# A change to a kernel

A Trainium2 kernel in Tile. Each change is traced through the code before it is run; then its result is given, and at the end why.

## The inputs

From the reference program:

~~~python
kernel_name = 'mk_seq_postln_d1_jaxref_r4_7253f3'
~~~

The reference program's inputs, by name, type and shape:

~~~text
L0_attn_x: float32 [8, 1024, 256]
L0_attn_Wq: float32 [256, 256]
L0_attn_bq: float32 [256]
L0_attn_Wk: float32 [256, 256]
L0_attn_bk: float32 [256]
L0_attn_Wv: float32 [256, 256]
L0_attn_bv: float32 [256]
L0_attn_Wo: float32 [256, 256]
L0_attn_bo: float32 [256]
L0_attn_ln_g: float32 [256]
L0_attn_ln_b: float32 [256]
L0_ffn_ln1_g: float32 [256]
L0_ffn_ln1_b: float32 [256]
L0_ffn_w1: float32 [1024, 256]
L0_ffn_b1: float32 [1024]
L0_ffn_ln2_g: float32 [1024]
L0_ffn_ln2_b: float32 [1024]
L0_ffn_w2: float32 [256, 1024]
L0_ffn_b2: float32 [256]
~~~

## The kernel

This version passes the check below.

~~~python
from contextlib import ExitStack
import concourse.bass as bass
import concourse.tile as tile
from concourse import mybir
from concourse.masks import make_identity
from concourse._compat import with_exitstack
F32 = mybir.dt.float32
I32 = mybir.dt.int32
F32R = mybir.dt.float32r
AF = mybir.ActivationFunctionType
ALU = mybir.AluOpType
AX = mybir.AxisListType
P = 128
EPS = 1e-5
ROUND = 12582912.0
RSQRT_SEED = float(0x5F3759DF)
@with_exitstack
def attn_ffn_postln_kernel(
    ctx: ExitStack,
    tc: tile.TileContext,
    x: bass.AP,
    wqkv: bass.AP,
    wo: bass.AP,
    w1: bass.AP,
    w2: bass.AP,
    rows: bass.AP,
    cols: bass.AP,
    out: bass.AP,
):
    nc = tc.nc
    B, N, C = x.shape
    HID = w1.shape[1]
    D = 16
    H = C // D
    KC = C // P
    HC = HID // P
    NT = N // P
    G = 4
    NB = NT // G
    TB = G * P
    const = ctx.enter_context(tc.tile_pool(name="const", bufs=1))
    xpool = ctx.enter_context(tc.tile_pool(name="xpool", bufs=1))
    small = ctx.enter_context(tc.tile_pool(name="small", bufs=4))
    big = ctx.enter_context(tc.tile_pool(name="big", bufs=1))
    ps = ctx.enter_context(tc.tile_pool(name="ps", bufs=2, space=bass.MemoryType.PSUM))
    wqkv_sb = const.tile([P, KC, 3 * C], F32, name="wqkv_sb")
    wo_sb = const.tile([P, KC, C], F32, name="wo_sb")
    t1 = const.tile([P, KC, HID], F32R, name="t1")
    t2 = const.tile([P, HC, C], F32R, name="t2")
    rows_sb = const.tile([P, 3, C], F32, name="rows_sb")
    cols_sb = const.tile([P, cols.shape[1]], F32, name="cols_sb")
    xs = [xpool.tile([P, NT, C], F32, tag=f"x{b}", name=f"x{b}") for b in range(B)]
    x0 = x[0].rearrange("(p t) c -> p t c", p=P)
    w3 = wqkv.rearrange("(k p) o -> p k o", p=P)
    bkv = const.tile([P, 2 * KC], F32, name="bkv")
    nc.sync.dma_start(xs[0][:, 0:G, :], x0[:, 0:G, :])
    nc.scalar.dma_start(wqkv_sb[:, :, C : 2 * C], w3[:, :, C : 2 * C])
    with nc.allow_non_contiguous_dma("two vectors of 256"):
        nc.gpsimd.dma_start(bkv, rows[C : 3 * C].rearrange("(i p) -> p i", p=P))
    nc.scalar.dma_start(wqkv_sb[:, :, 0:C], w3[:, :, 0:C])
    nc.gpsimd.dma_start(rows_sb[:, 0, :], rows[0:C].partition_broadcast(P))
    nc.sync.dma_start(xs[0][:, G:NT, :], x0[:, G:NT, :])
    nc.scalar.dma_start(cols_sb, cols)
    nc.scalar.dma_start(wo_sb, wo.rearrange("(k p) o -> p k o", p=P))
    nc.scalar.dma_start(wqkv_sb[:, :, 2 * C :], w3[:, :, 2 * C :])
    nc.gpsimd.dma_start(
        rows_sb[:, 1:3, :].rearrange("p a c -> p (a c)"),
        rows[3 * C : 5 * C].partition_broadcast(P),
    )
    for b in range(1, B):
        nc.sync.dma_start(xs[b], x[b].rearrange("(p t) c -> p t c", p=P))
    bq_b, bo_b, b2_b = rows_sb[:, 0, :], rows_sb[:, 1, :], rows_sb[:, 2, :]
    ln_g, ln_b = cols_sb[:, 0:2], cols_sb[:, 2:4]
    ln1_g, ln1_b = cols_sb[:, 4:6], cols_sb[:, 6:8]
    ln2_g, ln2_b = cols_sb[:, 8:16], cols_sb[:, 16:24]
    ident = const.tile([P, P], F32, name="ident")
    make_identity(nc, ident)
    ones = const.tile([P, P], F32, name="ones")
    nc.vector.memset(ones, 1.0)
    mask = const.tile([P, P], F32, name="mask")
    nc.gpsimd.memset(mask, 1.0)
    mask3 = mask.rearrange("p (h d) -> p h d", d=D)
    nc.gpsimd.affine_select(
        out=mask3, in_=mask3, compare_op=ALU.is_ge, fill=0.0, base=0,
        pattern=[[-D, P // D], [0, D]], channel_multiplier=1,
    )
    nc.gpsimd.affine_select(
        out=mask3, in_=mask3, compare_op=ALU.is_ge, fill=0.0, base=D - 1,
        pattern=[[D, P // D], [0, D]], channel_multiplier=-1,
    )
    def finish_all(steps):
        while True:
            try:
                next(steps)
            except StopIteration as end:
                return end.value
    def rsqrt(v, name):
        n = v.shape[1]
        y = small.tile([P, 2 * NT], F32, tag="ny", name=f"ny_{name}")[:, :n]
        t = small.tile([P, 2 * NT], F32, tag="nt", name=f"nt_{name}")[:, :n]
        yi = y.bitcast(I32)
        nc.vector.tensor_scalar(yi, v.bitcast(I32), 1, None, ALU.logical_shift_right)
        yield
        nc.vector.tensor_scalar(yi, yi, -1.0, RSQRT_SEED, ALU.mult, ALU.add)
        for step in range(3):
            yield
            nc.vector.tensor_tensor(t, y, y, ALU.mult)
            yield
            nc.vector.scalar_tensor_tensor(t, t, -0.5, v, ALU.mult, ALU.mult)
            yield
            nc.vector.scalar_tensor_tensor(y, t, 1.5, y, ALU.add, ALU.mult)
        return y
    gs1 = const.tile([P, KC], F32, name="gs1")
    inv2 = const.tile([P, 1], F32, name="inv2")
    brow = const.tile([P, HID], F32R, name="brow")
    ones_r = const.tile([P, P], F32R, name="ones_r")
    g2sum = const.tile([P, C], F32, name="g2sum")
    bout = const.tile([P, C], F32, name="bout")
    nc.vector.memset(ones_r.bitcast(F32), 1.0)
    def quantise(w, t_sb, inv, name):
        t_all = t_sb.rearrange("p a b -> p (a b)")
        n = t_all.shape[1]
        o = min(w.shape[1], 512)
        def pieces(what):
            for k in range(w.shape[0] // P):
                for c in range(0, w.shape[1], o):
                    piece = big.tile([P, TB], F32, tag="hA", bufs=4, name=f"{what}_{name}_{k}_{c}")
                    nc.sync.dma_start(piece[:, :o], w[k * P : (k + 1) * P, c : c + o])
                    yield k * w.shape[1] + c, piece[:, :o]
        def ahead(it):
            last = next(it)
            for piece in it:
                yield last
                last = piece
            yield last
        part = small.tile([P, 8], F32, tag="part", name=f"part_{name}")
        for i, piece in ahead(pieces("wm")):
            yield
            nc.vector.tensor_reduce(
                part[:, i // o : i // o + 1], piece, AX.X, ALU.add, apply_absolute_value=True
            )
        yield
        one = small.tile([P, 1], F32, tag="one", name=f"one_{name}")
        nc.vector.tensor_reduce(one, part[:, : n // o], AX.X, ALU.add)
        yield
        total = ps.tile([P, TB], F32, tag="tp", bufs=2, name=f"total_{name}")
        nc.tensor.matmul(total[:, 0:1], ones, one, start=True, stop=True)
        mean = small.tile([P, 1], F32, tag="mean", name=f"mean_{name}")
        nc.vector.tensor_scalar(mean, total[:, 0:1], 1.0 / (P * n), 1e-5, ALU.mult, ALU.max)
        scale = small.tile([P, 1], F32, tag="scale", name=f"scale_{name}")
        nc.vector.reciprocal(scale, mean)
        nc.vector.reciprocal(inv, scale)
        for i, piece in ahead(pieces("wq")):
            yield
            nc.vector.tensor_scalar(piece, piece, scale, 1.0, ALU.mult, ALU.min)
            nc.vector.tensor_scalar(piece, piece, -1.0, ROUND, ALU.max, ALU.add)
            nc.vector.tensor_scalar(t_all[:, i : i + o], piece, ROUND, None, ALU.subtract)
    def spread(made, cols, vec, name):
        if not made:
            made.append(big.tile([P, HC, P], F32, tag="h0", bufs=2, name=f"col_{name}"))
        for j in cols:
            nc.vector.tensor_scalar(made[0][:, j, :], ones, vec[:, j : j + 1], None, ALU.mult)
        return made[0]
    def prepare1():
        inv1 = const.tile([P, 1], F32, name="inv1")
        yield from quantise(w1, t1, inv1, "w1")
        nc.vector.tensor_scalar(gs1, ln1_g, inv1, None, ALU.mult)
        sel = const.tile([P, 1], F32, name="sel")
        nc.vector.tensor_tensor(sel, ident[:, 0:1], ident[:, 1:2], ALU.subtract)
        for j in range(0, HID, 512):
            yield
            b1_b = big.tile([P, TB], F32, tag="hA", bufs=4, name=f"b1_{j}")
            nc.sync.dma_start(
                b1_b, rows[5 * C + j : 5 * C + j + TB].partition_broadcast(P)
            )
            col = spread([], range(KC), ln1_b, f"1_{j}")
            yield
            pb = ps.tile([P, TB], F32, tag="tp", bufs=2, name=f"pb_{j}")
            for k in range(KC):
                nc.tensor.matmul(
                    pb, col[:, k, :], t1[:, k, j : j + 512].bitcast(F32),
                    start=(k == 0), stop=(k == KC - 1),
                )
            full = b1_b
            nc.vector.scalar_tensor_tensor(full, pb, inv1, b1_b, ALU.mult, ALU.add)
            yield
            hi = big.tile([P, TB], F32R, tag="hA", bufs=4, name=f"hi_{j}")
            nc.vector.tensor_copy(hi, full)
            nc.vector.tensor_scalar(full, full, ident[:, 1:2], None, ALU.mult)
            nc.vector.scalar_tensor_tensor(
                brow[:, j : j + 512], hi.bitcast(F32), sel, full, ALU.mult, ALU.add
            )
    def prepare2():
        yield from quantise(w2, t2, inv2, "w2")
        for i, vec in enumerate((ln2_g, ln2_b)):
            made = []
            for j in range(0, HC, 2):
                yield
                col = spread(made, (j, j + 1), vec, f"2_{i}")
            yield
            pg = ps.tile([P, TB], F32, tag="tp", bufs=2, name=f"ps2_{i}")
            for j in range(HC):
                nc.tensor.matmul(
                    pg[:, 0:C], col[:, j, :], t2[:, j, :].bitcast(F32),
                    start=(j == 0), stop=(j == HC - 1),
                )
            if i == 0:
                nc.vector.tensor_copy(g2sum, pg[:, 0:C])
            else:
                nc.vector.scalar_tensor_tensor(bout, pg[:, 0:C], inv2, b2_b, ALU.mult, ALU.add)
    rs2_all = const.tile([P, B * NT], F32, name="rs2_all")
    wo_c = const.tile([P, KC, C], F32, name="wo_c")
    crow = const.tile([P, C], F32, name="crow")
    def prepare0():
        yield
        col = spread([], range(KC), ln_b, "0")
        pc = ps.tile([P, TB], F32, tag="tp", bufs=2, name="ps_crow")
        for k in range(KC):
            nc.tensor.matmul(
                pc[:, 0:C], col[:, k, :], wo_sb[:, k, :], start=(k == 0), stop=(k == KC - 1)
            )
        nc.vector.tensor_tensor(crow, pc[:, 0:C], bo_b, ALU.add)
        yield
        pm = ps.tile([P, TB], F32, tag="tp", bufs=2, name="ps_mean")
        for k in range(KC):
            nc.vector.tensor_scalar(
                wo_c[:, k, :], wo_sb[:, k, :], ln_g[:, k : k + 1], None, ALU.mult
            )
            nc.tensor.matmul(
                pm[:, 0:C], ones, wo_c[:, k, :], start=(k == 0), stop=(k == KC - 1)
            )
        for k in range(KC):
            nc.vector.scalar_tensor_tensor(
                wo_c[:, k, :], pm[:, 0:C], -1.0 / C, wo_c[:, k, :], ALU.mult, ALU.add
            )
    order = ctx.enter_context(tc.manual_schedule())
    blocks = [(b, g) for b in range(B) for g in range(NB)]
    xT, q, qT, ekT, ek, pa = {}, {}, {}, {}, {}, {}
    mb, z, mx, a0, aT, sT, sm = {}, {}, {}, {}, {}, {}, {}
    ys, mvo = {}, {}
    def x_of(i):
        b, g = blocks[i]
        return xs[b][:, g * G : (g + 1) * G, :]
    def turned(dst, src, k, name):
        pt = ps.tile([P, TB], F32, tag="tp", bufs=2, name=name)
        for t in range(G):
            nc.tensor.transpose(pt[:, t * P : (t + 1) * P], src[:, t, k * P : (k + 1) * P], ident)
        nc.scalar.copy(dst, pt)
    def turn_x(i, k):
        if i >= len(blocks):
            return
        if k == 0:
            xT[i] = big.tile([P, KC, TB], F32, tag="xT", bufs=2, name=f"xT_{i}")
        turned(xT[i][:, k, :], x_of(i), k, f"ptx_{i}_{k}")
    def keys(i, c):
        b, g = blocks[i]
        if g == 0 and c == 0:
            mb[b] = small.tile([P, NB, KC], F32, tag="mb", name=f"mb_{b}")
            z[b] = small.tile([P, NB, KC], F32, tag="z", name=f"z_{b}")
        if c == 0:
            mx[i] = small.tile([P, KC], F32, tag="mx", name=f"mx_{i}")
            ekT[i] = []
        pk = ps.tile([P, TB], F32, tag="w", bufs=4, name=f"pk_{i}_{c}")
        for k in range(KC):
            nc.tensor.matmul(
                pk, wqkv_sb[:, k, C + c * P : C + (c + 1) * P], xT[i][:, k, :],
                start=(k == 0), stop=(k == KC - 1),
            )
        nc.vector.tensor_reduce(mx[i][:, c : c + 1], pk, AX.X, ALU.max)
        ekT[i].append(pk)
    def keys_exp(i):
        b, g = blocks[i]
        nb = small.tile([P, KC], F32, tag="nb", name=f"nb_{i}")
        nc.vector.tensor_tensor(mb[b][:, g, :], mx[i], bkv[:, 0:KC], ALU.add)
        more(1)
        nc.vector.tensor_tensor(nb, bkv[:, 0:KC], mb[b][:, g, :], ALU.subtract)
        dst = big.tile([P, KC, TB], F32, tag="ekT", name=f"ekT_{i}")
        for c in range(KC):
            nc.scalar.activation(
                dst[:, c, :], ekT[i][c], AF.Exp, bias=nb[:, c : c + 1],
                accum_out=z[b][:, g, c : c + 1],
            )
        ekT[i] = dst
    def turn_keys(i, t):
        if t == 0:
            ek[i] = big.tile([P, G, C], F32, tag="ek", name=f"ek_{i}")
        pt = ps.tile([P, TB], F32, tag="tp", bufs=2, name=f"pte_{i}_{t}")
        for n in range(2):
            for c in range(KC):
                nc.tensor.transpose(
                    pt[:, (n * KC + c) * P : (n * KC + c + 1) * P],
                    ekT[i][:, c, (t + n) * P : (t + n + 1) * P], ident,
                )
        nc.scalar.copy(ek[i][:, t : t + 2, :].rearrange("p t c -> p (t c)"), pt)
    def queries(i, t):
        if t == 0:
            q[i] = big.tile([P, G, C], F32, tag="q", bufs=2, name=f"q_{i}")
        pq = ps.tile([P, 2, C], F32, tag="w", bufs=4, name=f"pq_{i}_{t}")
        for n in range(2):
            for k in range(KC):
                nc.tensor.matmul(
                    pq[:, n, :], xT[i][:, k, (t + n) * P : (t + n + 1) * P],
                    wqkv_sb[:, k, 0:C], start=(k == 0), stop=(k == KC - 1),
                )
        nc.vector.tensor_tensor(
            q[i][:, t : t + 2, :], pq, bq_b.unsqueeze(1).to_broadcast([P, 2, C]), ALU.add
        )
    def heads(i):
        return q[i].rearrange("p t (h d) -> p (t h) d", d=D)
    def queries_max(i):
        qm = small.tile([P, G * H], F32, tag="qm", bufs=2, name=f"qm_{i}")
        nc.vector.tensor_reduce(qm, heads(i), AX.X, ALU.max)
        nc.gpsimd.tensor_tensor(
            heads(i), heads(i), qm.unsqueeze(2).to_broadcast([P, G * H, D]), ALU.subtract
        )
    def queries_exp(i):
        nc.scalar.activation(heads(i), heads(i), AF.Exp)
    def queries_sum(i):
        rq = small.tile([P, G * H], F32, tag="rq", bufs=2, name=f"rq_{i}")
        nc.vector.tensor_reduce(rq, heads(i), AX.X, ALU.add)
        more(1)
        nc.vector.reciprocal(rq, rq)
        nc.gpsimd.tensor_tensor(
            heads(i), heads(i), rq.unsqueeze(2).to_broadcast([P, G * H, D]), ALU.mult
        )
    def turn_queries(i, k):
        if not 0 <= i < len(blocks):
            return
        if k == 0:
            qT[i] = big.tile([P, KC, TB], F32, tag="qT", bufs=3, name=f"qT_{i}")
        turned(qT[i][:, k, :], q[i], k, f"ptq_{i}_{k}")
    def keys_x(i, c):
        if c == 0:
            pa[i] = ps.tile([P, KC, C], F32, tag="w", bufs=4, name=f"pa_{i}")
        for t in range(G):
            nc.tensor.matmul(
                pa[i][:, c, :], ek[i][:, t, c * P : (c + 1) * P], x_of(i)[:, t, :],
                start=(t == 0), stop=(t == G - 1),
            )
    def blocks_sum(b):
        m = small.tile([P, KC], F32, tag="m", name=f"m_{b}")
        nc.vector.tensor_tensor(m, mb[b][:, 0, :], mb[b][:, 1, :], ALU.max)
        e = small.tile([P, NB, KC], F32, tag="e", name=f"e_{b}")
        more(1)
        nc.vector.tensor_tensor(
            e, mb[b], m.unsqueeze(1).to_broadcast([P, NB, KC]), ALU.subtract
        )
        nc.scalar.activation(e, e, AF.Exp)
        return e, m
    def blocks_scale(b, e, m):
        nc.vector.tensor_tensor(z[b], z[b], e, ALU.mult)
        more(1)
        nc.vector.tensor_tensor(m, z[b][:, 0, :], z[b][:, 1, :], ALU.add)
        more(1)
        nc.vector.reciprocal(m, m)
        more(1)
        nc.vector.tensor_tensor(e, e, m.unsqueeze(1).to_broadcast([P, NB, KC]), ALU.mult)
        for c in range(KC):
            nc.scalar.activation(
                a0[b][:, c, :], a0[b][:, c, :], AF.Copy, scale=e[:, 0, c : c + 1]
            )
    def blocks_add(b, e):
        for c in range(KC):
            nc.vector.scalar_tensor_tensor(
                a0[b][:, c, :], pa[2 * b + 1][:, c, :], e[:, 1, c : c + 1], a0[b][:, c, :],
                ALU.mult, ALU.add,
            )
    def state_turn(b):
        pt = ps.tile([P, TB], F32, tag="tp", bufs=2, name=f"pta_{b}")
        for k in range(KC):
            for c in range(KC):
                nc.tensor.transpose(
                    pt[:, (k * KC + c) * P : (k * KC + c + 1) * P],
                    a0[b][:, c, k * P : (k + 1) * P], ident,
                )
        aT[b] = big.tile([P, KC, C], F32, tag="aT", name=f"aT_{b}")
        nc.scalar.copy(aT[b].rearrange("p k c -> p (k c)"), pt)
    def state_values(b):
        pst = ps.tile([P, TB], F32, tag="tp", bufs=2, name=f"pst_{b}")
        sT[b] = big.tile([P, KC, P], F32, tag="sT", name=f"sT_{b}")
        for c in range(KC):
            for k in range(KC):
                nc.tensor.matmul(
                    pst[:, c * P : (c + 1) * P],
                    wqkv_sb[:, k, 2 * C + c * P : 2 * C + (c + 1) * P],
                    aT[b][:, k, c * P : (c + 1) * P], start=(k == 0), stop=(k == KC - 1),
                )
        for c in range(KC):
            nc.vector.scalar_tensor_tensor(
                sT[b][:, c, :], pst[:, c * P : (c + 1) * P], bkv[:, KC + c : KC + c + 1],
                mask, ALU.add, ALU.mult,
            )
    def state_out(b, c):
        if c == 0:
            sm[b] = big.tile([P, KC, P + C], F32, tag="sm", name=f"sm_{b}")
        pm = ps.tile([P, TB], F32, tag="tp", bufs=2, name=f"psm_{b}_{c}")
        s0, m0 = (0, P) if c == 0 else (C, 0)
        nc.tensor.transpose(pm[:, s0 : s0 + P], sT[b][:, c, :], ident)
        nc.tensor.matmul(
            pm[:, m0 : m0 + C], sT[b][:, c, :], wo_c[:, c, :], start=True, stop=True
        )
        nc.scalar.copy(sm[b][:, c, :], pm[:, 0 : P + C])
    def attend(i, t):
        if not 0 <= i < len(blocks):
            return
        b, g = blocks[i]
        if g == 0 and t == 0:
            mvo[b] = small.tile([P, NT, 2], F32, tag="mvo", name=f"mvo_{b}")
        if t == 0:
            ys[i] = big.tile([P, G, C], F32, tag="y", bufs=5, name=f"y_{i}")
        po = ps.tile([P, TB], F32, tag="o", bufs=2, name=f"po_{i}_{t}")
        for c in range(KC):
            nc.tensor.matmul(
                po[:, c * P : c * P + P + C], qT[i][:, c, t * P : (t + 1) * P],
                sm[b][:, c, :], start=(c == 0), stop=(c == KC - 1), skip_group_check=True,
            )
        o = big.tile([P, KC, P], F32, tag="o", bufs=4, name=f"o_{i}_{t}")
        nc.scalar.copy(o, po.rearrange("p (i c) -> p i c", c=P)[:, 0:4:3, :])
        nc.scalar.copy(ys[i][:, t, :], po[:, P : P + C])
        st = small.tile([P, 6], F32, tag="sto", name=f"sto_{i}_{t}")
        def rest():
            nc.vector.bn_stats(st, o.rearrange("p i c -> p (i c)"))
            yield
            nc.vector.bn_aggr(mvo[b][:, g * G + t, :], st)
        soon.append(rest())
    def norm(b, tiles):
        xb, n = xs[b], len(tiles)
        lo, hi = tiles[0], tiles[-1] + 1
        v = small.tile([P, 2 * NT], F32, tag="nv", name=f"nvo_{b}_{lo}")[:, :n]
        nc.vector.tensor_scalar(v, mvo[b][:, lo:hi, 1], EPS, None, ALU.add)
        yield
        rs = yield from rsqrt(v, f"o_{b}_{lo}")
        yield
        mv = small.tile([P, NT, 2], F32, tag="mvy", name=f"mvy_{b}_{lo}")[:, :n, :]
        late = []
        for t in tiles:
            nc.vector.scalar_tensor_tensor(
                xb[:, t, :], ys[2 * b + t // G][:, t % G, :], rs[:, t - lo : t - lo + 1],
                xb[:, t, :], ALU.mult, ALU.add,
            )
            yield
            st = small.tile([P, 6], F32, tag="st", name=f"st_y_{b}_{t}")
            nc.vector.bn_stats(st, xb[:, t, :])
            yield
            nc.vector.bn_aggr(mv[:, t - lo, :], st)
            yield
        v = small.tile([P, 2 * NT], F32, tag="nv", name=f"nvy_{b}_{lo}")[:, : 2 * n]
        nc.vector.tensor_scalar(v[:, :n], mv[:, :, 1], EPS, None, ALU.add)
        yield
        nc.vector.tensor_scalar(v[:, n:], mv[:, :, 1], 1.0 + EPS, EPS * EPS, ALU.mult, ALU.add)
        yield
        rs = yield from rsqrt(v, f"y_{b}_{lo}")
        yield
        sh = small.tile([P, NT], F32, tag="shy", name=f"shy_{b}_{lo}")[:, :n]
        nc.vector.scalar_tensor_tensor(sh, mv[:, :, 0], -1.0, rs[:, :n], ALU.mult, ALU.mult)
        rs2 = rs2_all[:, b * NT + lo : b * NT + hi]
        yield
        nc.vector.tensor_tensor(rs2, rs[:, n:], rs[:, :n], ALU.mult)
        yield
        nc.vector.tensor_tensor(rs2, rs2, v[:, :n], ALU.mult)
        for t in tiles:
            yield
            nc.scalar.activation(
                xb[:, t, :], xb[:, t, :], AF.Identity,
                bias=sh[:, t - lo : t - lo + 1], scale=rs[:, t - lo : t - lo + 1],
            )
    SLOTS = len(blocks) * HC
    LEAD = HC + 3
    h0, hT, h, u, pf, mv, rs, sc, ms = {}, {}, {}, {}, {}, {}, {}, {}, {}
    def halves(hi, lo, src, gain):
        nc.scalar.activation(hi, src, AF.Copy, scale=gain)
        nc.vector.scalar_tensor_tensor(lo, src, gain, hi.bitcast(F32), ALU.mult, ALU.subtract)
    def enter(i):
        b, g = blocks[i]
        h0[i] = big.tile([P, G, C], F32, tag="h0", bufs=2, name=f"h0_{i}")
        rs2 = rs2_all[:, b * NT + g * G : b * NT + (g + 1) * G]
        nc.gpsimd.tensor_tensor(
            h0[i], x_of(i), rs2.unsqueeze(2).to_broadcast([P, G, C]), ALU.mult
        )
        nc.gpsimd.tensor_tensor(
            x_of(i), x_of(i), bout.unsqueeze(1).to_broadcast([P, G, C]), ALU.add
        )
    def turn_input(i, k):
        if k == 0:
            tag, bufs = ("xT", 2) if i % 2 == 0 else ("qT", 3)
            hT[i] = [
                big.tile([P, KC, TB], F32R, tag=tag, bufs=bufs, name=f"hT_{i}_{s}")
                for s in range(2)
            ]
        pt = ps.tile([P, TB], F32, tag="tp", bufs=2, name=f"pth_{i}_{k}")
        for t in range(G):
            nc.tensor.transpose(
                pt[:, t * P : (t + 1) * P], h0[i][:, t, k * P : (k + 1) * P], ident
            )
        halves(hT[i][0][:, k, :], hT[i][1][:, k, :], pt, gs1[:, k : k + 1])
    def hidden(m):
        i, t, half = m // HC, m % HC // 2, m % 2
        if half == 0:
            if t == 0:
                h[i] = []
                mv[i] = small.tile([P, 2 * G, 2], F32, tag="mvh", name=f"mvh_{i}")
                if i == 0:
                    nc.vector.memset(mv[i][:, :G, :], 1.0)
            tag, bufs = ("hA", 4) if i % 2 == 0 else ("y", 5)
            h[i].append(big.tile([P, HID], F32, tag=tag, bufs=bufs, name=f"h_{i}_{t}"))
            h[i, t] = small.tile([P, 2], F32, tag="total", name=f"total_{i}_{t}")
        cols_j = slice(half * 512, (half + 1) * 512)
        ph = ps.tile([P, TB], F32, tag="w", bufs=4, name=f"ph_{m}")
        for s in range(2):
            for k in range(KC):
                nc.tensor.matmul(
                    ph, hT[i][s][:, k, t * P : (t + 1) * P], t1[:, k, cols_j],
                    start=(s == 0 and k == 0), stop=False,
                )
        nc.tensor.matmul(ph, ones_r, brow[:, cols_j], start=False, stop=True)
        nc.scalar.activation(
            h[i][t][:, cols_j], ph, AF.Gelu, accum_out=h[i, t][:, half : half + 1]
        )
        if half == 1:
            nc.vector.tensor_scalar(
                mv[i][:, G + t, 0:1], h[i, t][:, 0:1], h[i, t][:, 1:2], -1.0 / HID,
                ALU.add, ALU.mult,
            )
    def squares(i, t):
        sq = big.tile([P, HID], F32, tag="sq", name=f"sq_{i}_{t}")
        nc.scalar.activation(
            sq, h[i][t], AF.Square, bias=mv[i][:, G + t, 0:1], accum_out=mv[i][:, G + t, 1:2]
        )
    def turn(s):
        i, j = s // HC, s % HC
        tag, bufs = (("q", 2), ("ekT", 1), ("q", 2), ("ek", 1))[s % 4]
        u[s] = big.tile([P, 2, TB], F32R, tag=tag, bufs=bufs, name=f"u_{s}")
        pt = ps.tile([P, TB], F32, tag="tp", bufs=2, name=f"pt2_{s}")
        for t in range(G):
            nc.tensor.transpose(
                pt[:, t * P : (t + 1) * P], h[i][t][:, j * P : (j + 1) * P], ident
            )
        halves(u[s][:, 0, :], u[s][:, 1, :], pt, ln2_g[:, j : j + 1])
    def product(s):
        i, j = s // HC, s % HC
        if j == 0:
            pf[i] = [
                ps.tile([P, 2, C], F32, tag="o", bufs=2, name=f"pf_{i}_{n}") for n in range(2)
            ]
        for t in range(G):
            for n in range(2):
                nc.tensor.matmul(
                    pf[i][t // 2][:, t % 2, :], u[s][:, n, t * P : (t + 1) * P], t2[:, j, :],
                    start=(j == 0 and t % 2 == 0 and n == 0),
                    stop=(j == HC - 1 and n == 1), skip_group_check=True,
                )
    def finish(i, mean, rs):
        b, g = blocks[i]
        sh = small.tile([P, G], F32, tag="sh", name=f"sh_{i}")
        nc.vector.scalar_tensor_tensor(sh, mean, -1.0, rs, ALU.mult, ALU.mult)
        for t in range(G):
            x_t = x_of(i)[:, t, :]
            nc.gpsimd.tensor_scalar(
                x_t, x_t, rs[:, t : t + 1], sh[:, t : t + 1], ALU.mult, ALU.add
            )
        nc.sync.dma_start(
            out[b].rearrange("(p t) c -> p t c", p=P)[:, g * G : (g + 1) * G, :], x_of(i)
        )
    def add_mean(i, t):
        x_t = x_of(i)[:, t, :]
        nc.vector.scalar_tensor_tensor(x_t, g2sum, ms[i][:, t : t + 1], x_t, ALU.mult, ALU.add)
    def result_stats(i, t):
        if i == len(blocks) - 1 and t == 0:
            mv[i + 1] = small.tile([P, 2 * G, 2], F32, tag="mvh", name=f"mvh_{i + 1}")
        st = small.tile([P, 6], F32, tag="st", name=f"st_f3_{i}_{t}")
        nc.vector.bn_stats(st, x_of(i)[:, t, :])
        nc.vector.bn_aggr(mv[i + 1][:, t, :], st)
    def norms(s):
        i, j = s // HC, s % HC
        if j in (0, 1) and i > 0:
            result_stats(i - 1, 2 * j)
            result_stats(i - 1, 2 * j + 1)
        if i == len(blocks):
            return
        if j == 2:
            v = small.tile([P, 2 * G], F32, tag="nv", name=f"nv_f_{i}")
            nc.vector.tensor_scalar(v[:, :G], mv[i][:, :G, 1], EPS, None, ALU.add)
            nc.vector.tensor_scalar(v[:, G:], mv[i][:, G:, 1], 1.0 / HID, EPS, ALU.mult, ALU.add)
            rs[i] = finish_all(rsqrt(v, f"f_{i}"))
        if j == 3:
            if i > 0:
                finish(i - 1, mv[i][:, :G, 0], rs[i][:, :G])
            sc[i] = small.tile([P, G], F32, tag="sc", name=f"sc_{i}")
            nc.vector.tensor_scalar(sc[i], rs[i][:, G:], inv2, None, ALU.mult)
            ms[i] = small.tile([P, G], F32, tag="ms", name=f"ms_{i}")
            nc.vector.tensor_tensor(ms[i], sc[i], mv[i][:, G:, 0], ALU.mult)
        if j in (4, 5):
            add_mean(i, 2 * j - 8)
            add_mean(i, 2 * j - 7)
    def outputs(i):
        for t in range(G):
            x_t = x_of(i)[:, t, :]
            nc.vector.scalar_tensor_tensor(
                x_t, pf[i][t // 2][:, t % 2, :], sc[i][:, t : t + 1], x_t, ALU.mult, ALU.add
            )
    def ffn_slots():
        enter(0)
        turn_input(0, 0)
        turn_input(0, 1)
        for s in range(-LEAD, SLOTS):
            yield
            m = s + LEAD
            if m < SLOTS:
                if m % HC == 0 and m // HC + 1 < len(blocks):
                    enter(m // HC + 1)
                hidden(m)
                if m % HC in (5, 6) and m // HC + 1 < len(blocks):
                    turn_input(m // HC + 1, m % HC - 5)
            if 0 <= s + 2 < SLOTS:
                turn(s + 2)
            if m % 2 == 0 and 2 <= m < SLOTS + 2:
                squares((m - 2) // HC, (m - 2) % HC // 2)
            if s >= 0:
                norms(s)
                product(s)
                if s % HC == HC - 1:
                    outputs(s // HC)
        norms(SLOTS)
        norms(SLOTS + 1)
        last = len(blocks) - 1
        v = small.tile([P, 2 * NT], F32, tag="nv", name="nv_last")[:, :G]
        nc.vector.tensor_scalar(v, mv[last + 1][:, :G, 1], EPS, None, ALU.add)
        finish(last, mv[last + 1][:, :G, 0], finish_all(rsqrt(v, "last")))
    def preparations():
        yield from prepare0()
        yield from prepare1()
        yield from prepare2()
    prep, soon, later, slots = preparations(), [], [], ffn_slots()
    def more(n):
        for _ in range(n):
            for queue in (soon, later):
                while queue and next(queue[0], soon) is soon:
                    queue.pop(0)
                if queue:
                    break
    def slot():
        if ffn:
            next(slots, None)
    turn_x(0, 0)
    turn_x(0, 1)
    for i in range(len(blocks) + NB):
        real, ffn = i < len(blocks), i >= len(blocks)
        b, g = i // NB, i % NB
        first = g == 0 and b > 0
        if first:
            blocks_add(b - 1, e)
        if real:
            keys(i, 0)
        more(3)
        turn_x(i + 1, 0)
        if first:
            state_turn(b - 1)
        slot()
        if real:
            keys(i, 1)
            keys_exp(i)
        more(3)
        if first:
            state_values(b - 1)
        slot()
        if real:
            queries(i, 0)
        next(prep, None)
        more(3)
        turn_x(i + 1, 1)
        if g == 1 and real:
            e, m = blocks_sum(b)
        if first:
            state_out(b - 1, 0)
            slot()
            state_out(b - 1, 1)
        else:
            attend(i - NB, 0)
        more(4)
        slot()
        if real:
            queries(i, 2)
            more(1)
            queries_max(i)
        if first:
            attend(i - NB, 0)
        more(4)
        if real:
            turn_keys(i, 0)
        if g == 1 and real:
            blocks_scale(b, e, m)
        attend(i - NB, 1)
        next(prep, None)
        more(4)
        slot()
        if real:
            turn_keys(i, 2)
        turn_queries(i - 1, 0)
        attend(i - NB, 2)
        more(4)
        slot()
        if real:
            queries_exp(i)
            keys_x(i, 0)
        next(prep, None)
        more(4)
        turn_queries(i - 1, 1)
        if real:
            queries_sum(i)
        attend(i - NB, 3)
        more(4)
        slot()
        if real:
            keys_x(i, 1)
            if g == 0:
                a0[b] = big.tile([P, KC, C], F32, tag="a0", bufs=2, name=f"a0_{b}")
                nc.scalar.copy(a0[b], pa[i])
            nc.gpsimd.tensor_tensor(
                x_of(i), x_of(i), crow.unsqueeze(1).to_broadcast([P, G, C]), ALU.add
            )
        more(4)
        if i > 0:
            next(prep, None)
        if b == B:
            later.append(norm(B - 1, range(g * G, (g + 1) * G)))
        elif g == 1 and b > 0:
            later.append(norm(b - 1, range(NT)))
        if i == len(blocks) - 1:
            for _ in prep:
                pass
    for _ in slots:
        more(12)
    more(1000)
_OUT_SHAPE = (8, 1024, 256)
def kernel(**inputs):
    import numpy as _np
    import concourse.bacc as _bacc
    import concourse.tile as _tile
    from concourse import mybir as _mybir
    from concourse.bass_utils import run_bass_kernel_spmd as _run
    a = {name: _np.asarray(v) for name, v in inputs.items()}
    at = {name[len("L0_attn_"):]: v for name, v in a.items() if name.startswith("L0_attn_")}
    ff = {name[len("L0_ffn_"):]: v for name, v in a.items() if name.startswith("L0_ffn_")}
    laid = {
        "x": at["x"],
        "wqkv": _np.concatenate([at["Wq"].T, at["Wk"].T, at["Wv"].T], axis=1),
        "wo": at["Wo"].T,
        "w1": ff["w1"].T,
        "w2": ff["w2"].T,
        "rows": _np.concatenate([at["bq"], at["bk"], at["bv"], at["bo"], ff["b2"], ff["b1"]]),
        "cols": _np.concatenate(
            [at["ln_g"], at["ln_b"], ff["ln1_g"], ff["ln1_b"], ff["ln2_g"], ff["ln2_b"]]
        ).reshape(-1, 128).T,
    }
    nc = _bacc.Bacc("TRN2", target_bir_lowering=False, num_devices=1)
    arrays, args = {}, []
    for name, v in laid.items():
        v = _np.ascontiguousarray(v)
        arrays[f"in_{name}_dram"] = v
        args.append(nc.dram_tensor(f"in_{name}_dram", v.shape, _mybir.dt.from_np(v.dtype), kind="ExternalInput").ap())
    args.append(nc.dram_tensor("out_0_dram", _OUT_SHAPE, _mybir.dt.float32, kind="ExternalOutput").ap())
    with _tile.TileContext(nc) as tc:
        attn_ffn_postln_kernel(tc, *args)
    r = _run(nc, [arrays], core_ids=[0])
    return r.results[0]["out_0_dram"]
~~~

## The check

Each version is built for the chip and then run in the instruction-level simulator with its race detector on. The run must end, and the outputs must be finite and agree with the reference within bounds. A version can fail by a data race, a semaphore race, a deadlock, NaN or inf, wrong values, a read of memory that it has not written, or a refusal by the build. The simulator fills memory that was never written with NaN and refuses most reads of bytes that still belong to an earlier tile. Tile gives a tile its slot at its first write; tiles of one tag take their slots in the order in which the code first writes them, while other ready work may be reordered; a deadlock over slots is found when the kernel is built.

## Change 1, to the kernel above

~~~diff
--- before.py
+++ after.py
@@ -459,7 +459,7 @@
         yield
         nc.vector.tensor_tensor(rs2, rs2, v[:, :n], ALU.mult)
         for t in tiles:
-            yield
+            yield True
             nc.scalar.activation(
                 xb[:, t, :], xb[:, t, :], AF.Identity,
                 bias=sh[:, t - lo : t - lo + 1], scale=rs[:, t - lo : t - lo + 1],
@@ -634,10 +634,17 @@
     def more(n):
         for _ in range(n):
             for queue in (soon, later):
-                while queue and next(queue[0], soon) is soon:
+                while queue:
+                    scalar = next(queue[0], soon)
+                    if scalar is not soon:
+                        break
                     queue.pop(0)
                 if queue:
                     break
+            else:
+                return
+            if scalar:
+                return
     def slot():
         if ffn:
             next(slots, None)
@@ -730,7 +737,8 @@
                 pass
     for _ in slots:
         more(12)
-    more(1000)
+    while soon or later:
+        more(1)
 _OUT_SHAPE = (8, 1024, 256)
 def kernel(**inputs):
     import numpy as _np
~~~

### Trace

1. The diff, hunk by hunk.
 - `norm`: the `yield` in front of each last `nc.scalar.activation` becomes `yield True`. It touches `xb`, `sh` and `rs` (tags `shy`, `ny`) only by timing.
 - `more`: the inner loop keeps the yielded value in `scalar`. It returns when both queues are empty, and also after a true value.
 - Tail: `more(1000)` becomes `while soon or later: more(1)`.
 No shape, tag, bank or index changes. What changes is where the queued instructions stand in code order.

2. Is `scalar` ever unbound or stale at `if scalar: return`? The `for queue` loop breaks only when its queue is non-empty, which means the inner loop ended by `break` with a value just obtained. If both queues drain, the `else` returns first. Popping order and the priority of `soon` are unchanged, so this closes.

3. Does the tail drain everything? Each `more(1)` advances or pops one generator, and nothing is appended there. `while soon or later` ends only with both empty, so the last activations are issued. Closed.

4. Sizes. `_OUT_SHAPE` gives B=8, N=1024, C=256. `cols[8:16]` for `ln2_g` gives HID=1024. So HC=8, NT=8, G=4, NB=2, there are 16 blocks, and `i` runs 0..17.
 Yields of `norm` with 8 tiles: 1, then 10 from `rsqrt`, 1, 24 for the tile loop, 2, 10, 3. That is 51 plain yields, followed by 8 true ones. With 4 tiles there are 39 plain and 4 true.
 The reads of `ys` come just before yields 13, 16, 19 and so on.

5. Middle trips, i=4 and i=5 with `norm(0)`. The `more` calls of a g=0 trip add to 40 units, and four go to `soon`, leaving 36. In i=5 the calls are 3,1,3,3,1,4,1,4,1,1,1,4,4,4,1,4,4.
 The remaining 15 plain yields are reached after the seventh call, one unit having gone to `attend`'s `rest`. The eighth call gives the first true yield, the next three calls one each, then one each for the following four. The call after `attend(i - NB, 3)` issues the last activation. So `norm(0)` ends inside i=5, before `norm(1)` is appended, and no backlog forms while trips are real.

6. Last trips. `norm(6)` is appended at the end of i=15, `norm(7, 0..3)` at the end of i=16, and `norm(7, 4..7)` at the end of i=17. In these trips `real` is false, so the calls are 3,3,3 and seven of 4: 37 units, 33 after `soon`.
 Before the change, 66 units were available. `norm(6)` took 59, and the first part of `norm(7)` got 7.
 After it, i=16 gives 33 units. In i=17 the first five calls bring the count to 49. The call after `attend(i - NB, 1)` spends one unit on `soon`, then reaches 50, 51 and the first true yield. The four calls left give one each, so five true yields stand at the end of i=17 and `norm(7)` has not begun.

7. Where is the FFN by then? `slot()` runs 7 times in i=16 (the `first` branch has one more) and 6 times in i=17. The first `next(slots)` only performs `enter(0)` and the two `turn_input` calls. The other 12 execute m=0..11. Then `for _ in slots: more(12)` runs m=12 with its `more`, and so on.
 New order: true yields 6, 7 and 8 after m=12, 13 and 14. The last activation of `norm(6)` and the start of `norm(7, 0..3)` come after m=15.
 Do the FFN's `enter` calls now overtake the norm? `enter(12)` stands at m=88 and `enter(14)` at m=104, whereas the second part of `norm(7)` ends near m=29. No stale x is read.

8. Does the longer life of `rs` (tag `ny`, 4 slots) block? Between `ny_y_6` and its last read after m=15, only `ny_f_0` at m=13 is created. The parts of `norm(7)` meet one FFN `rsqrt` each. Tags `shy` and `mvy` get no other tenants. Closed.

9. Does the later start of `norm(7, 0..3)` hold other tiles? It reads `ys[14]`, tag `y`, `bufs=5`. `hidden` uses the same tag for odd blocks: `tag, bufs = ("hA", 4) if i % 2 == 0 else ("y", 5)`. So `h_1_0` to `h_1_3` are first written at m=8, 10, 12 and 14.
 Before the first of them, `ys[11]` to `ys[15]` hold the five slots. `ys[11]` ended with `norm(5)`. `norm(6)` reads `ys[12]` and `ys[13]` by its yield 36, which is in the first calls of i=17, before m=8. Hence `h_1_0`, `h_1_1` and `h_1_2` get slots.

10. `h_1_3` at m=14: live are `ys[14]`, `ys[15]`, `h_1_0`, `h_1_1`, `h_1_2`, five of five. A slot must come from `ys[14]`.
 In the original order, the first part of `norm(7)` had 7 units, then 19 after m=12 and 31 after m=13. Its four `ys[14]` reads were complete by unit 22, so they stood before m=14. That is a just-in-time release.
 In the new order these reads follow m=15, hence follow the first write of `h_1_3` in code.

11. Can another holder leave instead? `h_1_0` to `h_1_2` are last read by `turn(8)` to `turn(15)`, and each transposes `h[i][t]` for all four t, including `h_1_3`. `ys[15]` waits for the later part of `norm(7)`. Neither helps.

12. Can the late reads run anyway? The Gelu of m=14 on ScalarE needs the slot. At m=15, `nc.vector.tensor_scalar(mv[i][:, G + t, 0:1], h[i, t][:, 0:1], ...)` on VectorE needs the totals of both Gelus. The `norm(7)` instructions stand after it on VectorE, and the Trainium skill says the ScalarE and VectorE queues are strict FIFO. So VectorE waits for ScalarE, ScalarE waits for the slot, and the slot waits for VectorE's later instruction.
 The kernel enters `tc.manual_schedule()`, which points to code order being kept. If ready work were lifted past the blocked Gelu, the cycle could open; the printed lines do not show that.

13. Weighing: the numerics and the generator logic close, and no race follows, since the dependencies remain tracked. The fault is the slot cycle on tag `y`: `h_1_3` needs the slot of `ys[14]`, whose readers were pushed behind it by one true yield per `more` call. The forecast is a deadlock over slots, found at the build.

Verdict before the run: it deadlocks (chance of passing: 8 in 100).

### Result

The version deadlocked.

~~~text
DeadlockException: Deadlock detected!
Tile h_1_3_3407 (needed by I-3415, InstActivation from kernel.py::516) is waiting for a slot of tag 'y' of pool 'big' (bufs=5); all of that tag's slots are held by h_1_0_3218, h_1_1_3272, h_1_2_3329, y_14_3049, y_15_3201.
Tile pt2_6_3455 (needed by I-3456, InstMatmult from kernel.py::535) is waiting for a slot of tag 'tp' of pool 'ps' (bufs=2); all of that tag's slots are held by pt2_5_3424, pth_2_1_3416.
If the tiles on a line above must be live at the same time, raise bufs= for their tag or give some of them another tag.
  line 770, in kernel: with _tile.TileContext(nc) as tc:
~~~

## Trying a fix

Step 10 found it: `h_1_3` needs the slot of `y_14`; the message's five holders of tag `y` match. `pt2_6` is a consequence, behind ScalarE's blocked Gelu. `if scalar:` in `more` must not hold a norm back while the next one waits in `later`.

~~~diff
--- before.py
+++ after.py
@@ -644,5 +644,5 @@
             else:
                 return
-            if scalar:
+            if scalar and len(later) < 2:
                 return
     def slot():
~~~

In i=17 `norm(6)` has a successor queued, so the 66 units again finish its 59 and give `norm(7, 0..3)` 7. That part reaches 31 units after m=13, past its last `ys[14]` read at 22. The second part starts after m=15 and reads `ys[15]` by m=16, well before `h_3_0` at m=24. Batches 0 to 5 and the last half still spread their activations. A fault masked by the deadlock is the remaining risk, a small one. Chance of passing: 91 in 100.

The patched version passed the check.

The run passed, which confirms that the slot cycle on tag `y` is gone; the patched version was not run on a chip. The patch cures the fault and gives up the spreading for `norm(6)` and the first half of `norm(7)`. "must not hold a norm back" is too strong: what is needed is 22 units of `norm(7)` before m=14. Making `yield True` in `norm` depend on `b` is another place, not run.

## Why change 1 failed

The deciding rule is slot at first write, in the order that `tc.manual_schedule()` takes from the code: the last reader of the old tile must be able to run without the write that needs its slot. Here the readers of `ys[14]` stand behind that write in code and on VectorE, whose earlier instructions wait for it. Before the change nothing but the pacing of `more` protected these lines, since no late activation ended a call early and the reads of `ys[14]` fell before m=14. The patched version restores that pacing, with `bufs` unchanged.

On a chip. The build stops while the instructions are being ordered, so no program exists and nothing reaches a chip.

The trace in hindsight. Steps 9 and 10 decided it, and they hold: the slots of tag `y` were all taken, and the reads of `ys[14]` had moved past m=14. The counts in step 6 stand on recount. Step 12 names the m=15 `tensor_scalar` as what stops VectorE; the VectorE instruction of `halves` at m=14 already waits on a ScalarE activation behind the Gelu, so VectorE is held sooner, by the same cycle. The doubt left open in step 12, whether later work could pass the blocked Gelu, is settled by the message: `pth_2_1` and `pt2_5`, which TensorE first writes after that Gelu in code, already hold slots, so work of another engine did pass it, but the readers of `ys[14]` on VectorE did not. The patched version keeps one late activation per `more` call where no other norm waits in `later`, and it passed.

To carry over. When a change alters how many queued steps each call issues in a manually ordered kernel, recount for every tag shared between phases whether the old tile's last read still stands before the write that needs its slot; where it does not, check whether that read can still run without the write, through its engine's order and its data.
